# A change to a kernel

A Trainium2 kernel in raw Bass. Each change is traced through the code before it is run; then its result is given, and at the end why.

## The inputs

From the reference program:

~~~python
kernel_name = 'mk_cond_seq_d2_seqx_r8_5b48ae'
~~~

The reference program's inputs, by name, type and shape:

~~~text
x: float32 [32, 128, 128]
cond_1024: float32 [32, 128]
mask_BxSxSx11_ik0: int32 [32, 128, 128, 11]
L0_cond_W_mod: float32 [128, 768]
L0_cond_b_mod: float32 [768]
L0_cond_W_qkv: float32 [128, 3072]
L0_cond_W_out: float32 [1024, 128]
L0_cond_b_out: float32 [128]
L0_cond_W1: float32 [128, 512]
L0_cond_b1: float32 [512]
L0_cond_W2: float32 [512, 128]
L0_cond_b2: float32 [128]
L1_cond_W_self: float32 [128, 256]
L1_cond_b_self: float32 [128]
L1_cond_w_bias: float32 [11]
L1_cond_b_bias: float32 []
L1_cond_Wq: float32 [2, 128, 128]
L1_cond_bq: float32 [2, 128]
L1_cond_Wk: float32 [2, 128, 128]
L1_cond_bk: float32 [2, 128]
L1_cond_Wout: float32 [2, 16, 8, 128]
L1_cond_bout: float32 [2, 128]
~~~

## The kernel

This version passes the check below. Parts that the changes do not touch are left out, as marked.

~~~python
import numpy as np
import concourse.bass as bass
from concourse import mybir
from contextlib import ExitStack
B, T, D = 32, 128, 128
PAIRS = B // 2
HEADS, DH = 16, 64
INNER = HEADS * DH
CHUNKS = INNER // 128
MLP = 512
MCH = MLP // 128
EPS = 1e-5
QSCALE = DH ** -0.5
NG = 20
L = 11
GH, GD = 16, 8
GSCALE = float(GD) ** -0.5
NEG = -9000000000000000.0
COLS = 8
BM = 2 * NG
ROWCH = B * NG // 128
# ... lines 22 to 27 left out
class Kept:
    pass
# ... lines 30 to 32 left out
        self.parts = parts
class Step:
    def __init__(self, half, par):
        self.half, self.par, self.n = half, par, half * 2 + par
def zero_wait(eng, s, value):
    if not isinstance(value, int) or value > 0:
        eng.wait_ge(s, value)
KEPT = 12
def setup_phase(nc, g, a, ctx):
    def sb(name, shape, dt=F32):
        return ctx.enter_context(nc.sbuf_tensor(name, shape, dt))
    def sem(name):
        return ctx.enter_context(nc.semaphore(name))
# ... lines 46 to 102 left out
    def gpsimd(pool):
        pool.memset(g.ident[:], 0.0).then_inc(ident_steps, 1)
        pool.wait_ge(ident_steps, 1)
        pool.affine_select(out=g.ident[:], in_=g.ident[:], compare_op=ALU.not_equal, fill=1.0, base=0,
                           pattern=[[-1, 128]], channel_multiplier=1).then_inc(ident_steps, 1)
        small = [(b2T[:], a["b2T"]), (b_outT[:], a["b_out"].rearrange("(p o) -> p o", o=1))]
        for dst, src in small:
            pool.dma_start(dst, src).then_inc(small_loaded, 16)
# ... lines 111 to 115 left out
    def scalar(act):
        act.wait_ge(cond_loaded, 16)
        act.activation(sigT[:], cT[:], ACT.Exp, scale=-1.0).then_inc(sig_exp, 1)
# ... lines 119 to 132 left out
    def save_columns(dve, part):
        dve.wait_ge(cols_ready, 1)
        dve.wait_ge(b_modT_loaded, 16)
        for n, j in list(enumerate(COL_OF))[part]:
# ... lines 137 to 164 left out
    def multiply_identity(pe, count):
        for n in range(count):
            pe.matmul(g.bank[2][:, 0:128], g.ident[:], g.ident[:], start=True, stop=True)
    def tensor(pe):
        pe.wait_ge(ident_steps, 2)
        multiply_identity(pe, WARM)
        pe.wait_ge(silu_steps, 3)
        pe.wait_ge(wmod_loaded, 16)
        for n, j in enumerate(COL_OF):
            last = pe.matmul(col_ps[:, n, :], w_mod[:, j, :], siluT[:], start=True, stop=True)
        last.then_inc(cols_ready, 1)
# ... lines 176 to 178 left out
    def wait_high(pe, steps):
        pe.wait_ge(hi_ready, steps)
# ... lines 181 to 188 left out
def edge_phase(nc, g, ctx):
    def sem(name):
        return ctx.enter_context(nc.semaphore(name))
    TS = T // PAIRS
    CELLS = BM + ROWCH * TS
    raw = g.early[:, 0:CELLS * L].bitcast(I32).rearrange("p (r l) -> p r l", l=L)
    val = g.early[:, CELLS * L:2 * CELLS * L].rearrange("p (r l) -> p r l", l=L)
    off = g.early[:, 0:PAIRS * BM]
# ... lines 197 to 201 left out
    sums_turned = sem("e_sums_turned")
# ... lines 203 to 206 left out
    LOADS = 1 + ROWCH
    def sums_of(i, which):
        at = bass.ds(i * TS, TS) if not isinstance(i, int) else slice(i * TS, i * TS + TS)
        return g.sums[:, which].rearrange("p (j t) -> p j t", j=CELLS // TS)[:, :, at]
    def load(sp, i):
        toks = bass.ds(i * TS, TS) if not isinstance(i, int) else slice(i * TS, i * TS + TS)
        sp.dma_start(raw[:, 0:BM, :].rearrange("p r l -> p (r l)"),
                     adj_p[i][:, :, 0:NG, :].rearrange("b t m l -> t b (m l)")).then_inc(cells_loaded, 16)
        for c in range(ROWCH):
            dst = raw[:, BM + c * TS:BM + c * TS + TS, :].rearrange("p t l -> p (t l)")
# ... lines 217 to 228 left out
                           ALU.mult).then_inc(cells_weighted, 1)
    def sum_labels(dve, i):
        dve.wait_ge(cells_weighted, i + 1)
# ... lines 232 to 243 stand in the diff
        dve.tensor_scalar(off, g.sums[:, 0, first], 0.0, NEG, ALU.is_le, ALU.mult).then_inc(off_made, 1)
        dve.wait_ge(off_made, 1)
        dve.scalar_tensor_tensor(out=off, in0=g.sums[:, 1, first], scalar=g.b_bias[:], in1=off,
                                 op0=ALU.add, op1=ALU.add).then_inc(off_made, 1)
        dve.wait_ge(off_made, 2)
        dve.tensor_copy(g.sums[:, 0, first].rearrange("p (i j k) -> p i j k", i=PAIRS, k=TS),
                        off.rearrange("p (j i k) -> p i j k", i=PAIRS, k=TS)).then_inc(g.edges_made, 1)
    def make_turned_bias(dve):
        first = slice(0, PAIRS * BM)
        by_row = lambda t, m: t.rearrange("p (r m) -> p r m", m=m)
        from_rows = lambda bank: [(by_row(bank[:, 0:4 * T], MAIN), slice(0, MAIN)),
                                  (by_row(bank[:, 4 * T:5 * T], REST), slice(MAIN, NG))]
        dve.wait_ge(g.edges_made, 1)
        dve.wait_ge(sums_turned, 1)
        for src, at in from_rows(g.bank[0]):
# ... lines 259 to 264 stand in the diff
                                            op1=ALU.add)
        last.then_inc(g.edges_made, 1)
    return Programs(load=load, wait_raw_free=wait_raw_free, cast=cast, sum_cells=sum_cells, weigh=weigh, sum_labels=sum_labels,
                    turn_sums=turn_sums, make_bias=make_bias,
                    make_turned_bias=make_turned_bias)
def attention_phase(nc, g, ctx, setup, ffn, graph, edges):
    def sb(name, shape, dt=F32):
        return ctx.enter_context(nc.sbuf_tensor(name, shape, dt))
    def sem(name):
        return ctx.enter_context(nc.semaphore(name))
    x_in = sb("x_in", [128, 2, D])
    x_res = sb("x_res", [128, 2, D])
    gate_cols = sb("gate_cols", [128, 2, 2])
# ... lines 278 to 296 left out
    s_ps = [g.bank[n][:].rearrange("p (e j k) -> p e j k", e=2, j=4) for n in range(2)]
    t_ps = [g.bank[2][:, 512 * n:512 * n + 512] for n in range(2)]
    proj_ps = [g.bank[3][:, 512 * n:512 * n + 512] for n in range(2)]
    last_pT = [pT, g.wide[:, CHUNKS * 2 * T:CHUNKS * 2 * T + 8 * T].rearrange("p (m t) -> p m t", m=8)]
    last_ps = [t_ps[0], proj_ps[0]]
    TURNED, WEIGHTED = (1, 2, 5, 6), (3, 4, 7, 8)
# ... lines 303 to 313 left out
    gate_cols_ready = sem("gate_cols_ready")
# ... lines 315 to 317 left out
    gated = sem("gated")
# ... lines 319 to 340 left out
    def wait_saved(eng, i, k):
        eng.wait_ge(proj_saved[k % 2], task_count(i, k))
    def wait_bank(eng, i, k):
        zero_wait(eng, proj_saved[k % 2], task_count(i, k) - 1)
    def more(i, k):
        return not isinstance(i, int) or 0 <= i + k < PAIRS
    LAST = PAIRS - 1
    def run_bodies(eng, body, last_body):
        body(0)
        body(1)
        with eng.Fori(2, PAIRS - 2) as i:
            body(i)
        body(PAIRS - 2)
        last_body()
    def load_x(eng, i):
        eng.dma_start(x_in[:], g.x_p[i]).then_inc(x_loaded, 16)
    def load_residual(eng, i):
        eng.dma_start(x_res[:], g.x_p[i]).then_inc(residual_loaded, 16)
    def sync(sp):
        def body(i):
# ... lines 361 to 367 left out
            if more(i, 1):
                edges.parts["wait_raw_free"](sp, i + 1)
                edges.parts["load"](sp, i + 1)
# ... lines 371 to 379 left out
        edges.parts["load"](sp, 0)
# ... lines 381 to 383 left out
        run_bodies(sp, body, last_body)
# ... lines 385 to 427 left out
    def tensor(pe):
        def turn_x(i):
            pe.wait_ge(xhat_ready, i * 2 + 4)
            wait_bank(pe, i, XT)
            for b in range(2):
                last = pe.transpose(proj_ps[0][:, b * T:b * T + T], xhat[:, b, :], g.ident[:])
            last.then_inc(proj_full[0], 1)
        def project_qk(i, k, parts=(None, None)):
            c = (QK0 + QK1).index(k)
            wait_bank(pe, i, k)
            for which in range(2):
                dst = proj_ps[k % 2][:, which * 256:which * 256 + 256]
                cols = slice(which * INNER + c * 128, which * INNER + c * 128 + 128)
                if parts[which] is not None:
                    setup.parts["wait_high"](pe, parts[which] + 1)
                pe.matmul(dst, g.wq_hi[:, cols], xT_hi[:], start=True, stop=False)
                pe.matmul(dst, g.wq_hi[:, cols], xT_lo[:], start=False, stop=False)
                if parts[which] is not None:
                    pe.wait_ge(g.part_split[parts[which]], 1)
# ... lines 447 to 508 left out
        def turn_back(i):
            pe.wait_ge(gated, i)
            for b in range(2):
                last = pe.transpose(proj_ps[1][:, (2 + b) * T:(3 + b) * T], gatedT[:, b, :], g.ident[:])
            last.then_inc(turned_back, 1)
# ... lines 514 to 713 left out
    def vector(dve):
# ... lines 715 to 741 left out
        def row_max(i, unit):
            par = unit % 2
            dve.wait_ge(scores_ready, i * 4 + (unit + 1))
            dve.tensor_reduce(out=neg_max[:, par, :].rearrange("p (e j) -> p e j", e=2), in_=s_ps[par],
                              op=ALU.max, axis=AX.X, negate=True).then_inc(max_ready, 1)
# ... lines 747 to 766 left out
        def gate(i):
            dve.tensor_copy(gate_cols[:], g.modT[:, bass.ds(i * 2 - 2, 2), 6:8]
                            if not isinstance(i, int) else g.modT[:, 2 * i - 2:2 * i, 6:8]
                            ).then_inc(gate_cols_ready, 1)
            dve.wait_ge(gate_cols_ready, i)
# ... lines 772 to 775 left out
            last.then_inc(gated, 1)
        def residual(i):
            dve.wait_ge(residual_loaded, i * 16)
            if not isinstance(i, int) or i > 1:
                dve.wait_ge(x1_stored, (i - 1) * 16)
            dve.wait_ge(turned_back, i)
            flat = lambda t: t[:].rearrange("p b f -> p (b f)")
            dve.tensor_tensor(flat(x1), proj_ps[1][:, 2 * T:4 * T], flat(x_res), ALU.add).then_inc(proj_saved[1], 1)
        def body(i):
# ... lines 785 to 815 left out
            if nxt:
                row_max(i, 5)
# ... lines 818 to 822 left out
        def save_last(unit, grp):
            count = LAST * 4 + (unit + 1) if grp else LAST * 8 + TURNED[unit]
            dve.wait_ge(turn_full[grp], count)
# ... lines 826 to 837 left out
        def last_body():
            invert_sums(LAST, 1)
            ffn.parts["moments_first"](dve)
            row_max(LAST, 2)
            save_last(0, 0)
            save_last(0, 1)
            row_max(LAST, 3)
# ... lines 845 to 849 left out
            gate(LAST)
            save_last_oT(0)
            residual(LAST)
# ... lines 853 to 855 left out
            edges.parts["sum_cells"](dve, LAST)
# ... lines 857 to 859 left out
            gate(PAIRS)
            residual(PAIRS)
# ... lines 862 to 864 left out
        def save_first(k, dst):
            dve.wait_ge(proj_full[k % 2], task_count(-1, k))
            dve.tensor_copy(dst, proj_ps[k % 2]).then_inc(proj_saved[k % 2], 1)
        part = setup.parts
        part["make_silu"](dve)
# ... lines 870 to 873 left out
        part["save_columns"](dve, slice(0, 2))
        part["wait_first_columns"](dve)
        modulate(-1)
        part["split"](dve, 0)
        part["save_columns"](dve, slice(2, 6))
        for k in range(2, 4):
            part["split"](dve, k)
        part["save_rows"](dve)
        part["split"](dve, 4)
        ln_moments(1)
        row_max(0, 0)
        dve.wait_ge(ln_stats_made, 6)
        ln_aggregate()
        save_first(V0[0], v[:, 0, 0:512])
        part["split"](dve, 5)
        row_max(0, 1)
        save_first(QK1[2], qk[:, (QK0 + QK1).index(QK1[2])].rearrange("p w b t -> p (w b t)"))
        invert_sums(0, 0)
        ln_apply(1)
        save_first(V0[1], v[:, 1, 0:512])
        part["split_w1"](dve)
        run_bodies(dve, body, last_body)
# ... lines 896 to 900 left out
def step_from(s, k):
    return Step(s.half + (s.par + k) // 2, (s.par + k) % 2)
def more(s, k):
    return not isinstance(s.n, int) or 0 <= s.n + k < PAIRS
def at(s, n):
    return isinstance(s.n, int) and s.n == n
def ffn_phase(nc, g, ctx, graph, edges):
    def sb(name, shape, dt=F32):
        return ctx.enter_context(nc.sbuf_tensor(name, shape, dt))
    def sem(name):
        return ctx.enter_context(nc.semaphore(name))
# ... lines 912 to 923 left out
    gate_cols = sb("f_gate_cols", [128, 2, 2, COLS])
# ... lines 925 to 930 left out
    hid_ps = [g.bank[n][:].rearrange("p (c t) -> p c t", c=MCH) for n in range(2)]
    first_turn_ps, next_turn_ps = g.bank[0][:, 0:2 * T], g.bank[2][:, 0:2 * T]
    back_ps = g.bank[2][:, 512:512 + 2 * D]
    out_ps = [g.bank[3][:, 512 * n:512 * n + 2 * T] for n in range(2)]
    x_loaded, res_loaded = sems("f_x_loaded"), sems("f_res_loaded")
    x2_stored = g.x2_stored
# ... lines 937 to 943 left out
    gate_cols_ready = sem("f_gate_cols_ready")
    turned = sem("f_turned")
    modulated = sem("f_modulated")
    xT_split = sem("f_xT_split")
    hid_full = sem("f_hid_full")
    gelu_done = sem("f_gelu_done")
    out_full = sem("f_out_full")
    gated = sem("f_gated")
# ... lines 952 to 967 stand in the diff
        def load_x(s):
            sp.dma_start(x_in[:, s.par], g.x1_p[s.n]).then_inc(x_loaded[s.par], 16)
        def body(s):
            if more(s, 4):
                sp.wait_ge(xhat_ready, step_from(s, 2).n * 2 + 2)
                if at(step_from(s, 4), PAIRS - 1):
                    sp.wait_ge(g.x1_stored, PAIRS * 16)
                load_x(step_from(s, 4))
        if first:
            sp.wait_ge(g.x1_stored, 2 * 16)
            load_x(Step(0, 0))
            load_x(Step(0, 1))
            return
# ... lines 981 to 987 stand in the diff
        def rstd_of(s):
            pool.wait_ge(meanvar_made, s.n * 2 + 2)
            pool.tensor_tensor(rstd[:], meanvar[:, :, 1], ln_const[:, 0], ALU.add).then_inc(var_eps, 1)
            pool.wait_ge(var_eps, s.n + 1)
            pool.tensor_tensor(rstd[:], rstd[:], ln_const[:, 1], ALU.pow).then_inc(rstd_made, 1)
        def store(s):
            pool.wait_ge(x2_ready, s.n + 1)
            pool.dma_start(g.x2_p[s.n], x2[:, s.par]).then_inc(x2_stored[s.par], 16)
        def body(s):
            if more(s, 2) and not at(s, -1):
                rstd_of(step_from(s, 2))
            if more(s, -2):
                store(step_from(s, -2))
                if more(s, 0):
                    if at(s, PAIRS - 1):
                        pool.wait_ge(g.x1_stored, PAIRS * 16)
                    load_res(s)
        if part == "second":
            rstd_of(Step(0, 1))
            return
        if part == "first":
# ... lines 1009 to 1011 left out
            rstd_of(Step(0, 0))
            return
# ... lines 1014 to 1020 stand in the diff
            zero_wait(pe, modulated, s.n)
            for b in range(2):
                last = pe.transpose(turn_ps(s)[:, b * T:b * T + T], xhat[:, b, :], g.ident[:])
            last.then_inc(turned, 1)
        def hidden(s, first):
            if first == 0:
                pe.wait_ge(xT_split, s.n * 2 + 2)
            for c in range(first, first + 2):
                dst, cols = hid_ps[s.par][:, c, :], slice(c * 128, c * 128 + 128)
                pe.matmul(dst, g.w1_hi[:, cols], xT_hi[:], start=True, stop=False)
                pe.matmul(dst, g.w1_hi[:, cols], xT_lo[:], start=False, stop=False)
                last = pe.matmul(dst, g.w1_lo[:, cols], xT_hi[:], start=False, stop=True)
            last.then_inc(hid_full, 1)
        def output(s):
            pe.wait_ge(gelu_done, s.n * 4 + 4)
            zero_wait(pe, gated, s.n - 1)
            for c in range(MCH):
                last = pe.matmul(out_ps[s.par], g.w2[:, c, :], hT[:, s.par, c, :],
                                 start=(c == 0), stop=(c == MCH - 1))
            last.then_inc(out_full, 1)
        def turn_back(s):
            pe.wait_ge(gated, s.n + 1)
            zero_wait(pe, x2_ready, s.n)
            for b in range(2):
                last = pe.transpose(back_ps[:, b * D:b * D + D], gatedT[:, b, :], g.ident[:])
            last.then_inc(turned_back, 1)
        def body(s):
            if more(s, 0):
                hidden(s, 0)
            if more(s, 1):
# ... lines 1051 to 1060 stand in the diff
                output(step_from(s, -1))
# ... lines 1062 to 1074 stand in the diff
    def scalar(act, first=False):
        def gelu(s, first):
            act.wait_ge(hid_full, s.n * 2 + (first // 2 + 1))
            for c in range(first, first + 2):
                act.activation(hT[:, s.par, c, :], hid_ps[s.par][:, c, :], ACT.Gelu,
                               bias=g.b1T[:, c:c + 1]).then_inc(gelu_done, 1)
        def modulate(s):
# ... lines 1082 to 1087 left out
            last.then_inc(modulated, 1)
        def gate(s):
            act.wait_ge(gate_cols_ready, s.n + 1)
            act.wait_ge(out_full, s.n + 1)
            zero_wait(act, turned_back, s.n)
            for b in range(2):
                last = act.activation(gatedT[:, b, :], out_ps[s.par][:, b * T:b * T + T], ACT.Identity,
                                      scale=gate_cols[:, s.par, b, 4:5], bias=gate_cols[:, s.par, b, 5:6])
            last.then_inc(gated, 1)
        def body(s):
            if more(s, 0):
                gelu(s, 0)
            if more(s, 1):
# ... lines 1101 to 1114 stand in the diff
            for b in range(2):
                dve.bn_stats(stats[:, b, :], x_in[:, s.par, b, :]).then_inc(stats_made, 1)
            dve.wait_ge(stats_made, s.n * 2 + 2)
# ... lines 1118 to 1125 left out
        def copy_cols(dst, s, ready):
            at = bass.ds(s.n * 2, 2) if not isinstance(s.n, int) else slice(2 * s.n, 2 * s.n + 2)
            dve.tensor_copy(dst[:, s.par], g.modT[:, at, :]).then_inc(ready, 1)
        def split(s):
            flat = xT[:].rearrange("p b t -> p (b t)")
            dve.wait_ge(modulated, s.n + 1)
# ... lines 1132 to 1135 left out
        def residual(s):
            flat = lambda t: t[:, s.par].rearrange("p b f -> p (b f)")
            dve.wait_ge(res_loaded[s.par], s.half * 16 + 16)
            zero_wait(dve, x2_stored[s.par], s.half * 16)
            dve.wait_ge(turned_back, s.n + 1)
            dve.tensor_tensor(flat(x2), back_ps, flat(x_res), ALU.add).then_inc(x2_ready, 1)
        def sum_rows(s):
            at = bass.ds(s.n * 2, 2) if not isinstance(s.n, int) else slice(2 * s.n, 2 * s.n + 2)
            dve.wait_ge(x2_ready, s.n + 1)
            dve.reduce_sum(g.row_sums[:, at], x2[:, s.par], AX.X).then_inc(g.rows_summed, 1)
        def body(s):
            if more(s, 2) and not at(s, -1):
                moments(step_from(s, 2))
            if more(s, 1) and not at(s, 0):
                copy_cols(mod_cols, step_from(s, 1), mod_cols_ready)
            if more(s, -1):
                copy_cols(gate_cols, step_from(s, -1), gate_cols_ready)
            if more(s, -2):
                residual(step_from(s, -2))
            if more(s, 1):
                split(step_from(s, 1))
            if more(s, -2):
                sum_rows(step_from(s, -2))
            if more(s, 2):
# ... lines 1160 to 1165 stand in the diff
        if part == "normalise":
            normalise(Step(0, 0))
            copy_cols(mod_cols, Step(0, 0), mod_cols_ready)
            moments(Step(0, 1))
            return
        if part == "split":
            split(Step(0, 0))
# ... lines 1173 to 1179 stand in the diff
                    turn_first=lambda pe: tensor(pe, True), modulate_first=lambda act: scalar(act, True),
                    split_first=lambda dve: vector(dve, "split"), moments_first=lambda dve: vector(dve, "moments"),
                    normalise_first=lambda dve: vector(dve, "normalise"),
                    load_gelu=lambda act: load_table(act, ACT.Gelu, tables_loaded))
def graph_phase(nc, g, ctx, edges):
    def sb(name, shape, dt=F32):
        return ctx.enter_context(nc.sbuf_tensor(name, shape, dt))
    def sem(name):
        return ctx.enter_context(nc.semaphore(name))
    def sems(name):
        return [sem(f"{name}{n}") for n in range(2)]
    HC = 128 // NG
    KC = HC * NG
    GCH = -(-GH // HC)
# ... lines 1194 to 1206 left out
    kT = sb("g_kT", [128, 2, 2, NG])
# ... lines 1208 to 1213 left out
    wT = sb("g_wT", [KC, 2, GCH, T])
    r_sum = sb("g_r_sum", [128, 2, 2, GH])
    o = g.late_outputs[:].rearrange("p (s b d f) -> p s b d f", s=2, b=2, d=2)
    o_sum = sb("g_o_sum", [128, 2, D])
# ... lines 1218 to 1226 stand in the diff
    x_loaded, res_loaded, q_row_loaded = sems("g_x_loaded"), sems("g_res_loaded"), sems("g_q_row_loaded")
    y_stored = sems("g_y_stored")
    nonzero_ready = sem("g_nonzero_ready")
# ... lines 1230 to 1234 left out
    q_full, q_saved = sem("g_q_full"), sem("g_q_saved")
    k_full, k_saved = sem("g_k_full"), sem("g_k_saved")
# ... lines 1237 to 1248 left out
    o_ready = sem("g_o_ready")
    o_added = sem("g_o_added")
    y_ready = sem("g_y_ready")
# ... lines 1252 to 1268 stand in the diff
    def mask_values(pool):
        pool.memset(v_mask[:], 1.0).then_inc(mask_steps, 1)
        pool.wait_ge(mask_steps, 1)
        steps = 1
        for c in range(GCH):
            heads = min(HC, GH - c * HC)
            part = v_mask[:, c * HC:c * HC + heads, :]
            for base, mult, step_h in ((0, 1, -NG), (NG - 1, -1, NG)):
                pool.affine_select(out=part, in_=part, compare_op=ALU.is_ge, fill=0.0, base=base,
                                   pattern=[[step_h, heads], [0, GD]], channel_multiplier=mult
                                   ).then_inc(mask_steps, 1)
                steps += 1
                pool.wait_ge(mask_steps, steps)
    def set_constants(dve):
        dve.wait_ge(g.kept_loaded, KEPT * 16)
        dve.wait_ge(mask_steps, 1 + 2 * GCH)
# ... lines 1285 to 1291 left out
        dve.tensor_tensor(b_gsum[:], b_gsum[:], g.b_self[:], ALU.add).then_inc(consts_set, 1)
    def sync(sp):
# ... lines 1294 to 1299 left out
        def store(s):
            sp.wait_ge(y_ready, s.n + 1)
            sp.dma_start(g.out_p[s.n], y[:, s.par]).then_inc(y_stored[s.par], 16)
        def body(s):
            if more(s, 4):
                done = step_from(s, 2)
                sp.wait_ge(self_saved, done.n + 1)
                load(step_from(s, 4))
            if more(s, -1):
                store(step_from(s, -1))
                if more(s, 1):
                    load_res(step_from(s, 1))
        for n in range(2):
            sp.wait_ge(g.x2_stored[n], 16)
# ... lines 1314 to 1326 stand in the diff
            pool.tensor_tensor(k_block[:, s.par, b], g.blockmask[:].rearrange("p (h m) -> p h m", h=GH).unsqueeze(1)
                               .broadcast_to([128, 2, GH, NG]),
                               kT[:, :, b, :].unsqueeze(2).broadcast_to([128, 2, GH, NG]),
                               ALU.mult).then_inc(k_block_ready, 1)
# ... lines 1331 to 1336 left out
        def add_output_bias(s):
            zero_wait(pool, o_added, s.n * 2 - 2)
            pool.wait_ge(self_saved, s.n + 1)
            pool.tensor_tensor(self_b[:, s.par], self_nat[:, s.par],
                               b_gsum[:].unsqueeze(1).broadcast_to([128, 2, D]), ALU.add).then_inc(self_b_ready, 1)
        def body(s):
            if more(s, -1):
                sum_outputs(step_from(s, -1))
            if more(s, 1):
                add_output_bias(step_from(s, 1))
# ... lines 1347 to 1359 stand in the diff
        def self_features(s):
            pe.wait_ge(xT_saved, s.n + 1)
            zero_wait(pe, q_saved, s.n)
            for b in range(2):
                last = pe.matmul(turns_ps[:, b * D:b * D + D], xT[:, b * T:b * T + T], g.w_self[:, 0, :],
                                 start=True, stop=True)
            last.then_inc(self_full, 1)
        def turn_self(s):
            pe.wait_ge(self_saved, s.n + 1)
            for b in range(2):
                last = pe.transpose(turns_ps[:, b * T:b * T + T], self_nat[:, s.par, b, :], g.ident[:])
            last.then_inc(selfT_full, 1)
        def keys(s):
# ... lines 1373 to 1383 stand in the diff
                                 selfT[:].rearrange("p b t -> p (b t)"), start=True, stop=True)
            last.then_inc(q_full, 1)
        def values(s, b):
# ... lines 1387 to 1390 left out
        def affinity(s, b):
            if b == 0:
                pe.wait_ge(q_saved, s.n + 1)
            pe.wait_ge(k_block_ready, unit_count(s, b))
            zero_wait(pe, shifted, unit_count(s, b) - 2)
            for d in range(2):
                last = pe.matmul(aff_ps[b][:, d].rearrange("p h m -> p (h m)"), qT[:, d, b, :],
                                 k_block[:, s.par, b, d].rearrange("p h m -> p (h m)"), start=True, stop=True)
            last.then_inc(aff_full, 1)
        def turn_w(s, b):
            pe.wait_ge(exp_done, unit_count(s, b))
            if b == 0 and more(s, 1):
                pe.wait_ge(k_saved, s.n + 2)
            for d in range(2):
                zero_wait(pe, wT_saved[d], unit_count(s, b) - 1)
                flat = w[:, b, d].rearrange("p h m -> p (h m)")
                for c in range(GCH):
                    rows = min(KC, HM - c * KC)
                    last = pe.transpose(wT_ps[d][0:rows, c * T:c * T + T], flat[:, c * KC:c * KC + rows],
                                        g.ident[:])
                last.then_inc(wT_full[d], 1)
        def weights_v(s, b):
            pe.wait_ge(v_saved, unit_count(s, b))
            for d in range(2):
                pe.wait_ge(wT_saved[d], unit_count(s, b))
                for c in range(GCH):
# ... lines 1417 to 1423 left out
        def body(s):
# ... lines 1425 to 1428 left out
            if nxt:
                affinity(step_from(s, 1), 0)
            if second and not at(s, -2):
# ... lines 1432 to 1434 left out
            if second and not at(s, -2):
                turn_self(step_from(s, 2))
            if here:
                turn_w(s, 1)
            if more(s, 3):
                turn_x(step_from(s, 3))
            if here:
                values(s, 1)
            if nxt:
                affinity(step_from(s, 1), 1)
            if second:
                keys(step_from(s, 2))
# ... lines 1447 to 1464 stand in the diff
        def save_selfT(s):
            act.wait_ge(selfT_full, s.n + 1)
            zero_wait(act, kv6_ready, s.n)
            act.activation(selfT[:].rearrange("p b t -> p (b t)"), turns_ps[:, 0:2 * T], ACT.Identity,
                           bias=g.b_selfT[:]).then_inc(selfT_saved, 1)
        def copy_keys(s):
            act.wait_ge(selfT_saved, s.n + 1)
            zero_wait(act, v_full, unit_count(step_from(s, -2), 1))
            act.activation(kvT6[:, s.par], selfT[:, :, 0:NG].unsqueeze(2).broadcast_to([128, 2, HC, NG]),
                           ACT.Copy).then_inc(kv6_ready, 1)
        def save_q(s):
            act.wait_ge(q_full, s.n + 1)
            for d in range(2):
                last = act.activation(qT[:, d].rearrange("p b t -> p (b t)"), turns_ps[:, d * 2 * T:d * 2 * T + 2 * T],
                                      ACT.Identity, bias=q_bias[:, d:d + 1], scale=GSCALE)
            last.then_inc(q_saved, 1)
        def save_k(s):
# ... lines 1482 to 1488 stand in the diff
            act.wait_ge(shifted, unit_count(s, b))
            flat = w[:, b].rearrange("p d h m -> p (d h m)")
            act.activation(flat, flat, ACT.Exp).then_inc(exp_done, 1)
        def save_wT(s, b):
            for d in range(2):
                act.wait_ge(wT_full[d], unit_count(s, b))
                full_rows = HM // KC
                act.activation(wT[:, d, 0:full_rows, :].rearrange("p c t -> p (c t)"),
                               wT_ps[d][0:KC, 0:full_rows * T], ACT.Copy)
                rest = HM - full_rows * KC
                act.activation(wT[0:rest, d, full_rows, :], wT_ps[d][0:rest, full_rows * T:GCH * T],
                               ACT.Copy).then_inc(wT_saved[d], 1)
        def body(s):
            here, nxt, second = more(s, 0), more(s, 1), more(s, 2)
            if here:
                save_wT(s, 0)
                weights(s, 1)
            if second and not at(s, -2):
                save_selfT(step_from(s, 2))
            if here:
                save_wT(s, 1)
            if more(s, 3):
                save_xT(step_from(s, 3))
            if nxt:
                weights(step_from(s, 1), 0)
            if second:
# ... lines 1515 to 1528 stand in the diff
            dve.tensor_scalar(nonzero[:], g.row_sums[:, at], 0.0, None, ALU.not_equal).then_inc(nonzero_ready, 1)
        def save_self(s):
            dve.wait_ge(nonzero_ready, s.n + 1)
# ... lines 1532 to 1534 left out
            for b in range(2):
                last = dve.scalar_tensor_tensor(out=self_nat[:, s.par, b, :], in0=q_row[:, s.par, b, :],
                                                scalar=nonzero[:, b:b + 1], in1=turns_ps[:, b * D:b * D + D],
# ... lines 1538 to 1543 left out
        def add_bias(s, b):
            dve.wait_ge(aff_full, unit_count(s, b))
            dve.tensor_tensor(aff_ps[b], aff_ps[b],
                              g.sums[:, :, bias_at(s, b)].unsqueeze(2)
                              .broadcast_to([128, 2, GH, NG]),
                              ALU.add).then_inc(biased, 1)
        by_head = lambda t: t.rearrange("p (d h) -> p d h", d=2)
        def row_max(s, b):
            dve.wait_ge(biased, unit_count(s, b))
            dve.reduce_max(by_head(w_max[:, b]), aff_ps[b], AX.X).then_inc(max_ready, 1)
        def shift_scores(s, b):
            dve.wait_ge(max_ready, unit_count(s, b))
            dve.tensor_tensor(w[:, b], aff_ps[b], by_head(w_max[:, b]).unsqueeze(3).broadcast_to([128, 2, GH, NG]),
                              ALU.subtract).then_inc(shifted, 1)
# ... lines 1558 to 1572 left out
        def body(s):
            here, nxt, second = more(s, 0), more(s, 1), more(s, 2)
            if here:
                add_bias(s, 1)
# ... lines 1577 to 1579 left out
            if here:
                row_max(s, 1)
                save_v(s, 0)
                shift_scores(s, 1)
            if second and not at(s, -2):
                save_self(step_from(s, 2))
            if nxt:
                add_bias(step_from(s, 1), 0)
# ... lines 1588 to 1590 left out
            if nxt:
                row_max(step_from(s, 1), 0)
            if here:
                save_v(s, 1)
            if nxt:
                shift_scores(step_from(s, 1), 0)
            if more(s, -1):
# ... lines 1598 to 1616 stand in the diff
            return ctx.enter_context(nc.sbuf_tensor(name, shape, dt))
        g = Kept()
        g.rows_d = nc.dram_tensor("rows_scratch", (B, D), F32, kind="Internal").ap()
# ... lines 1620 to 1626 left out
        g.ident = sb("ident", [128, 128])
# ... lines 1628 to 1646 left out
        g.gqk_w = sb("gqk_w", [128, 4, D])
# ... lines 1648 to 1658 left out
        g.x2_stored = [ctx.enter_context(nc.semaphore(f"x2_stored{n}")) for n in range(2)]
        g.early = sb("early", [128, 3 * INNER])
        g.sums = sb("edge_sums", [128, 2, PAIRS * BM + ROWCH * T])
        g.edges_made = ctx.enter_context(nc.semaphore("edges_made"))
        g.wide = sb("wide", [128, CHUNKS * 2 * 2 * T])
        g.bank = [ctx.enter_context(nc.psum_tensor(f"banks{n}", [128, 1024], F32)) for n in range(4)]
        setup = setup_phase(nc, g, a, ctx)
        edges = edge_phase(nc, g, ctx)
        graph = graph_phase(nc, g, ctx, edges)
        ffn = ffn_phase(nc, g, ctx, graph, edges)
        attention = attention_phase(nc, g, ctx, setup, ffn, graph, edges)
        with nc.Block() as block:
            @block.sync
            def _(sp):
                attention.sync(sp)
                ffn.sync(sp, attention.parts["store_last_x1"])
                graph.sync(sp)
            @block.gpsimd
            def _(pool):
                attention.gpsimd(pool)
                ffn.gpsimd(pool)
                graph.gpsimd(pool)
            @block.tensor
            def _(pe):
                attention.tensor(pe)
                ffn.tensor(pe)
                graph.tensor(pe)
            @block.scalar
            def _(act):
                attention.scalar(act)
                ffn.scalar(act)
                graph.scalar(act)
            @block.vector
            def _(dve):
                attention.vector(dve)
                ffn.vector(dve)
                graph.vector(dve)
# ... lines 1696 to 1728 left out
~~~

## The check

Each version is built for the chip and then run in the instruction-level simulator with its race detector on. The run must end, and the outputs must be finite and agree with the reference within bounds. A version can fail by a data race, a semaphore race, a deadlock, NaN or inf, wrong values, a read of memory that it has not written, or a refusal by the build. The simulator fills memory that was never written with NaN and refuses most reads of bytes that still belong to an earlier tile. The race detector takes semaphore waits and drains, with what follows from them, as order. Queue order serves between TensorE's matmuls and transposes, except in the row-tile case below; on another engine it does not order a compute instruction's write after an earlier compute instruction's read, whatever the distance. It also counts as data races, when nothing orders them, two engines on one PSUM bank and 32-partition quadrant, reads included; two matmuls from different row tiles of one tiling mode into one bank and quadrant; and two Pool instructions in which different Q7 cores both read or both write the same 16 partitions, the cores being counted from each operand's start partition. A wait on an engine's compute instruction covers its earlier compute instructions. Most reads of SBUF or PSUM bytes last written under another tensor's name are refused, padding included.

## Change 1, to the kernel above

~~~diff
--- before.py
+++ after.py
@@ -232,12 +232,11 @@
         dve.reduce_sum(sums_of(i, 1), val.rearrange("p (j k) l -> p j k l", k=TS), AX.X).then_inc(labels_summed, 1)
     def wait_raw_free(sp, i):
         sp.wait_ge(cells_cast, i)
-    def turn_sums(pe):
+    def turn_sums(pe, which):
         pe.wait_ge(labels_summed, PAIRS)
-        for which in range(2):
-            for c in range(ROWCH):
-                last = pe.transpose(g.bank[which][:, c * T:c * T + T],
-                                    g.sums[:, which, PAIRS * BM + c * T:PAIRS * BM + c * T + T], g.ident[:])
+        for c in range(ROWCH):
+            last = pe.transpose(g.bank[which][:, c * T:c * T + T],
+                                g.sums[:, which, PAIRS * BM + c * T:PAIRS * BM + c * T + T], g.ident[:])
         last.then_inc(sums_turned, 1)
     def make_bias(dve):
         first = slice(0, PAIRS * BM)
@@ -259,6 +258,7 @@
             last = dve.tensor_scalar(by_row(off, NG)[:, :, at], src, 0.0, NEG, ALU.is_le, ALU.mult)
         last.then_inc(off_made, 1)
         dve.wait_ge(off_made, 3)
+        dve.wait_ge(sums_turned, 2)
         for src, at in from_rows(g.bank[1]):
             last = dve.scalar_tensor_tensor(out=by_row(g.sums[:, 1, first], NG)[:, :, at], in0=src,
                                             scalar=g.b_bias[:], in1=by_row(off, NG)[:, :, at], op0=ALU.add,
@@ -952,16 +952,15 @@
     turned_back = sem("f_turned_back")
     x2_ready = sem("f_x2_ready")
     tables_loaded = sem("f_tables_loaded")
-    def run_bodies(eng, body, start_graph, start=0):
+    def run_bodies(eng, body, start=0, stop=PAIRS + 2):
         for n in range(start, 4):
             body(Step(n // 2, n % 2))
         with eng.Fori(2, PAIRS // 2 - 3) as r:
             body(Step(r, 0))
             body(Step(r, 1))
-        for n in range(PAIRS - 6, PAIRS + 2):
-            if n == PAIRS + 1 and start_graph:
-                start_graph(eng)
+        for n in range(PAIRS - 6, stop):
             body(Step(n // 2, n % 2))
+    pair = lambda n: Step(n // 2, n % 2)
     def turn_ps(s):
         return first_turn_ps if at(s, 0) else next_turn_ps
     def sync(sp, store_last_x1=None, first=False):
@@ -981,7 +980,7 @@
         sp.wait_ge(g.x1_stored, (PAIRS - 1) * 16)
         body(Step(-1, 0))
         store_last_x1(sp)
-        run_bodies(sp, body, None, start=-1)
+        run_bodies(sp, body, start=-1)
     def gpsimd(pool, part=None):
         def load_res(s):
             pool.dma_start(x_res[:, s.par], g.x1_p[s.n]).then_inc(res_loaded[s.par], 16)
@@ -1014,7 +1013,15 @@
         pool.wait_ge(g.x1_stored, (PAIRS - 1) * 16)
         load_res(Step(0, 0))
         load_res(Step(0, 1))
-        run_bodies(pool, body, None)
+        run_bodies(pool, body, stop=PAIRS)
+        begin = graph.parts["pool_steps"](pool)
+        begin.block_keys(pair(0), 0)
+        begin.block_keys(pair(0), 1)
+        begin.add_output_bias(pair(0))
+        store(pair(PAIRS - 2))
+        store(pair(PAIRS - 1))
+        begin.block_keys(pair(1), 0)
+        begin.block_keys(pair(1), 1)
     def tensor(pe, first=False):
         def turn(s):
             pe.wait_ge(xhat_ready, s.n * 2 + 2)
@@ -1051,10 +1058,6 @@
                 turn(step_from(s, 1))
             if more(s, 0):
                 hidden(s, 2)
-            if at(s, PAIRS):
-                output(step_from(s, -1))
-                turn_back(step_from(s, -2))
-                return
             if more(s, -2):
                 turn_back(step_from(s, -2))
             if more(s, -1):
@@ -1062,13 +1065,37 @@
         if first:
             turn(Step(0, 0))
             return
-        def start_graph(pe):
-            pe.wait_ge(gated, PAIRS - 1)
-            graph.parts["turn_first"](pe)
-            pe.wait_ge(gelu_done, PAIRS * 4)
-            edges.parts["turn_sums"](pe)
-            graph.parts["features_first"](pe)
-        run_bodies(pe, body, start_graph)
+        run_bodies(pe, body, stop=PAIRS - 1)
+        begin = graph.parts["tensor_steps"](pe)
+        pe.wait_ge(modulated, PAIRS)
+        begin.turn_x(pair(0))
+        hidden(pair(PAIRS - 1), 0)
+        begin.self_features(pair(0))
+        hidden(pair(PAIRS - 1), 2)
+        turn_back(pair(PAIRS - 3))
+        begin.turn_self(pair(0))
+        pe.wait_ge(gelu_done, (PAIRS - 1) * 4)
+        edges.parts["turn_sums"](pe, 0)
+        pe.wait_ge(gelu_done, PAIRS * 4)
+        edges.parts["turn_sums"](pe, 1)
+        pe.wait_ge(x2_ready, PAIRS - 2)
+        begin.keys(pair(0))
+        begin.queries(pair(0))
+        output(pair(PAIRS - 2))
+        begin.turn_x(pair(1))
+        pe.wait_ge(g.edges_made, 2)
+        begin.affinity(pair(0), 0)
+        begin.self_features(pair(1))
+        output(pair(PAIRS - 1))
+        begin.wait_keys(1)
+        turn_back(pair(PAIRS - 2))
+        begin.turn_self(pair(1))
+        begin.turn_x(pair(2))
+        turn_back(pair(PAIRS - 1))
+        begin.affinity(pair(0), 1)
+        begin.keys(pair(1))
+        begin.queries(pair(1))
+        pe.wait_ge(x2_ready, PAIRS)
     def load_table(act, func, inc):
         act.wait_ge(g.kept_loaded, KEPT * 16)
         act.activation(table_seen[:], g.b1T[:, 0:1], func).then_inc(inc, 1)
@@ -1101,14 +1128,32 @@
                 modulate(step_from(s, 1))
             if more(s, 0):
                 gelu(s, 2)
-            if at(s, PAIRS - 1):
-                load_table(act, ACT.Exp, tables_loaded)
+            if at(s, PAIRS - 2):
+                begin.save_xT(pair(0))
             if more(s, -1):
                 gate(step_from(s, -1))
         if first:
             modulate(Step(0, 0))
             return
-        run_bodies(act, body, graph.parts["save_first"])
+        begin = graph.parts["scalar_steps"](act)
+        run_bodies(act, body, stop=PAIRS - 1)
+        gelu(pair(PAIRS - 1), 0)
+        gelu(pair(PAIRS - 1), 2)
+        begin.save_selfT(pair(0))
+        begin.save_k(pair(0))
+        begin.wait_constants()
+        begin.save_q(pair(0))
+        begin.copy_keys(pair(0))
+        gate(pair(PAIRS - 2))
+        begin.save_xT(pair(1))
+        load_table(act, ACT.Exp, tables_loaded)
+        gate(pair(PAIRS - 1))
+        begin.save_selfT(pair(1))
+        begin.weights(pair(0), 0)
+        begin.save_xT(pair(2))
+        begin.save_k(pair(1))
+        begin.save_q(pair(1))
+        begin.copy_keys(pair(1))
     def vector(dve, part=None):
         def moments(s):
             dve.wait_ge(x_loaded[s.par], s.half * 16 + 16)
@@ -1160,6 +1205,8 @@
                 normalise(step_from(s, 2))
             if at(s, 1):
                 edges.parts["sum_labels"](dve, PAIRS - 1)
+            if at(s, PAIRS - 6):
+                edges.parts["make_bias"](dve)
         if part == "moments":
             moments(Step(0, 0))
             return
@@ -1173,7 +1220,26 @@
             normalise(Step(0, 1))
             copy_cols(mod_cols, Step(0, 1), mod_cols_ready)
             return
-        run_bodies(dve, body, graph.parts["self_first"])
+        run_bodies(dve, body, stop=PAIRS - 1)
+        begin = graph.parts["vector_steps"](dve)
+        copy_cols(gate_cols, pair(PAIRS - 2), gate_cols_ready)
+        begin.find_nonzero(pair(0))
+        begin.save_self(pair(0))
+        residual(pair(PAIRS - 3))
+        sum_rows(pair(PAIRS - 3))
+        copy_cols(gate_cols, pair(PAIRS - 1), gate_cols_ready)
+        edges.parts["make_turned_bias"](dve)
+        begin.find_nonzero(pair(1))
+        dve.wait_ge(g.edges_made, 2)
+        begin.add_bias(pair(0), 0)
+        begin.save_self(pair(1))
+        begin.row_max(pair(0), 0)
+        begin.shift_scores(pair(0), 0)
+        residual(pair(PAIRS - 2))
+        sum_rows(pair(PAIRS - 2))
+        residual(pair(PAIRS - 1))
+        sum_rows(pair(PAIRS - 1))
+        begin.find_nonzero(pair(2))
     return Programs(sync=sync, gpsimd=gpsimd, tensor=tensor, scalar=scalar, vector=vector,
                     rstd_first=lambda pool: gpsimd(pool, "first"), rstd_second=lambda pool: gpsimd(pool, "second"),
                     load_first=lambda sp: sync(sp, first=True),
@@ -1218,9 +1284,9 @@
     y = sb("g_y", [128, 2, 2, D])
     aff_ps = [g.bank[n][:].rearrange("p (d c) -> p d c", d=2)[:, :, 0:HM]
               .rearrange("p d (h m) -> p d h m", h=GH) for n in range(2)]
-    wT_ps = [g.bank[2][:, 512 * n:512 * n + GCH * T] for n in range(2)]
-    k_ps = g.bank[2][:, GCH * T:GCH * T + 2 * BM]
-    turns_ps = g.bank[3][:, 0:512]
+    wT_ps = [g.bank[3][:, 0:GCH * T], g.bank[2][:, 512:512 + GCH * T]]
+    first_k_ps, next_k_ps = g.bank[2][:, 768:768 + 2 * BM], g.bank[3][:, GCH * T:GCH * T + 2 * BM]
+    turns_ps = g.bank[2][:, 0:512]
     vo_ps = g.bank[3][:, 512:1024]
     v_ps = vo_ps[0:KC, 0:2 * GH * GD].rearrange("p (d h v) -> p d h v", d=2, h=GH)
     out_ps = vo_ps[:, 0:2 * GH * GW].rearrange("p (d h v) -> p d h v", d=2, h=GH)
@@ -1252,17 +1318,17 @@
     consts_set = sem("g_consts_set")
     mask_steps = sem("g_mask_steps")
     def run_bodies(eng, body):
-        for n in range(-1, 4):
+        for n in range(4):
             body(Step(n // 2, n % 2))
         with eng.Fori(2, PAIRS // 2 - 2) as r:
             body(Step(r, 0))
             body(Step(r, 1))
         for n in range(PAIRS - 4, PAIRS + 1):
             body(Step(n // 2, n % 2))
+    def k_ps(s):
+        return first_k_ps if at(s, 0) else next_k_ps
     def unit_count(s, b):
         return s.n * 2 + (b + 1)
-    zero = Step(0, 0)
-    first_step = Step(-1, 0)
     def bias_at(s, b):
         at = s.n * BM + b * NG
         return slice(at, at + NG) if isinstance(s.n, int) else bass.ds(at, NG)
@@ -1314,13 +1380,16 @@
             load(Step(0, n))
         for n in range(2):
             load_res(Step(0, n))
+        sp.wait_ge(g.x2_stored[0], 2 * 16)
+        body(Step(-1, 0))
+        sp.wait_ge(g.x2_stored[1], 2 * 16)
+        body(Step(-1, 1))
         for n in range(2):
             sp.wait_ge(g.x2_stored[n], PAIRS // 2 * 16)
-        body(first_step)
         run_bodies(sp, body)
         for n in range(2):
             sp.wait_ge(y_stored[n], PAIRS // 2 * 16)
-    def gpsimd(pool):
+    def gpsimd(pool, steps=False):
         def block_keys(s, b):
             if b == 0:
                 pool.wait_ge(k_saved, s.n + 1)
@@ -1347,13 +1416,18 @@
             if more(s, 2):
                 block_keys(step_from(s, 2), 0)
                 block_keys(step_from(s, 2), 1)
-        pool.wait_ge(consts_set, 1)
-        body(first_step)
+        if steps:
+            pool.wait_ge(consts_set, 1)
+            begin = Kept()
+            begin.block_keys, begin.add_output_bias = block_keys, add_output_bias
+            return begin
         run_bodies(pool, body)
-    def tensor(pe, part=None):
+    def tensor(pe, steps=False):
         def turn_x(s):
             pe.wait_ge(x_loaded[s.par], s.half * 16 + 16)
             zero_wait(pe, selfT_saved, s.n)
+            if at(s, 1):
+                pe.wait_ge(q_saved, 1)
             for b in range(2):
                 last = pe.transpose(turns_ps[:, b * T:b * T + T], x_in[:, s.par, b, :], g.ident[:])
             last.then_inc(xT_full, 1)
@@ -1373,11 +1447,11 @@
             pe.wait_ge(selfT_saved, s.n + 1)
             zero_wait(pe, wT_saved[0], unit_count(step_from(s, -2), 1))
             for d in range(2):
-                last = pe.matmul(k_ps[:, d * BM:d * BM + BM], g.gqk_w[:, 2 + d, :],
+                last = pe.matmul(k_ps(s)[:, d * BM:d * BM + BM], g.gqk_w[:, 2 + d, :],
                                  selfT[:, :, 0:NG], start=True, stop=True)
             last.then_inc(k_full, 1)
         def queries(s):
-            if more(s, 1):
+            if more(s, 1) and not at(s, 0):
                 pe.wait_ge(xT_saved, s.n + 2)
             for d in range(2):
                 last = pe.matmul(turns_ps[:, d * 2 * T:d * 2 * T + 2 * T], g.gqk_w[:, d, :],
@@ -1447,18 +1521,14 @@
                 queries(step_from(s, 2))
             if here:
                 weights_v(s, 1)
-        if part == "turn":
-            turn_x(zero)
-            return
-        if part == "features":
-            self_features(zero)
-            return
-        turn_self(zero)
-        pe.wait_ge(consts_set, 1)
-        body(first_step)
-        pe.wait_ge(g.edges_made, 2)
+        if steps:
+            begin = Kept()
+            begin.turn_x, begin.self_features, begin.turn_self = turn_x, self_features, turn_self
+            begin.keys, begin.queries, begin.affinity = keys, queries, affinity
+            begin.wait_keys = lambda count: pe.wait_ge(k_saved, count)
+            return begin
         run_bodies(pe, body)
-    def scalar(act, first=False):
+    def scalar(act, steps=False):
         def save_xT(s):
             act.wait_ge(xT_full, s.n + 1)
             act.activation(xT[:], turns_ps[:, 0:2 * T], ACT.Copy).then_inc(xT_saved, 1)
@@ -1482,7 +1552,7 @@
             zero_wait(act, k_block_ready, s.n * 2)
             act.wait_ge(k_full, s.n + 1)
             for d in range(2):
-                last = act.activation(kT[:, d].rearrange("p b m -> p (b m)"), k_ps[:, d * BM:d * BM + BM],
+                last = act.activation(kT[:, d].rearrange("p b m -> p (b m)"), k_ps(s)[:, d * BM:d * BM + BM],
                                       ACT.Identity, bias=g.gqk_b[:, 2 + d:3 + d])
             last.then_inc(k_saved, 1)
         def weights(s, b):
@@ -1515,14 +1585,14 @@
                 save_k(step_from(s, 2))
                 save_q(step_from(s, 2))
                 copy_keys(step_from(s, 2))
-        if first:
-            save_xT(zero)
-            return
-        save_selfT(zero)
-        act.wait_ge(consts_set, 1)
-        body(first_step)
+        if steps:
+            begin = Kept()
+            begin.save_xT, begin.save_selfT, begin.copy_keys = save_xT, save_selfT, copy_keys
+            begin.save_k, begin.save_q, begin.weights = save_k, save_q, weights
+            begin.wait_constants = lambda: act.wait_ge(consts_set, 1)
+            return begin
         run_bodies(act, body)
-    def vector(dve, first=False):
+    def vector(dve, steps=False):
         def find_nonzero(s):
             at = bass.ds(s.n * 2, 2) if not isinstance(s.n, int) else slice(2 * s.n, 2 * s.n + 2)
             dve.wait_ge(g.rows_summed, s.n + 1)
@@ -1598,19 +1668,17 @@
                 finish(step_from(s, -1))
             if more(s, 3):
                 find_nonzero(step_from(s, 3))
-        if first:
-            find_nonzero(zero)
-            edges.parts["make_bias"](dve)
-            save_self(zero)
-            edges.parts["make_turned_bias"](dve)
-            return
-        dve.wait_ge(g.edges_made, 2)
-        body(first_step)
+        if steps:
+            begin = Kept()
+            begin.save_self, begin.add_bias, begin.row_max = save_self, add_bias, row_max
+            begin.shift_scores = shift_scores
+            begin.find_nonzero = find_nonzero
+            return begin
         run_bodies(dve, body)
     return Programs(sync=sync, gpsimd=gpsimd, tensor=tensor, scalar=scalar, vector=vector, mask_values=mask_values,
                     set_constants=set_constants,
-                    turn_first=lambda pe: tensor(pe, "turn"), features_first=lambda pe: tensor(pe, "features"),
-                    save_first=lambda act: scalar(act, True), self_first=lambda dve: vector(dve, True))
+                    pool_steps=lambda pool: gpsimd(pool, True), tensor_steps=lambda pe: tensor(pe, True),
+                    scalar_steps=lambda act: scalar(act, True), vector_steps=lambda dve: vector(dve, True))
 def build(nc, a):
     with ExitStack() as ctx:
         def sb(name, shape, dt=F32):
~~~

### Trace

1. Hunks in order, with PAIRS=16.
- `turn_sums(pe, which)`: one `g.bank[which]` and one `sums_turned` per call.
- `make_turned_bias`: adds `sums_turned, 2` before reading bank[1].
- ffn `run_bodies`: `stop` replaces `start_graph`; `pair` is new.
- ffn sync: call form only.
- ffn gpsimd: stops at 16, then block_keys, bias and stores.
- ffn tensor: bodies to 14, then a hand-written interleaving.
- ffn scalar: `save_xT(0)` in body 14, then a tail.
- ffn vector: `make_bias` in body 10, then a tail.
- graph PSUM: turns_ps to bank[2][0:512], wT_ps[0] to bank[3][0:384], k_ps split in two.
- graph run_bodies: starts at 0.
- graph sync: two early bodies behind `x2_stored` 32.
- graph gpsimd/tensor/scalar/vector: return step functions; `k_ps(s)`; extra waits in `turn_x` and `queries`.

2. Coverage of moved work. Old ffn bodies 15 to 17 gave PE hidden(15), turn_back(13..15), output(14,15); ACT gelu(15), load_table, gate(14,15); DVE gate columns 14 and 15, residual and sum_rows 13..15; Pool's bodies 16 and 17 gave store(14,15). Each occurs once in the tails. Old graph bodies -2 and -1 gave PE turn_x(1), keys(0), queries(0), then affinity(0,0), self_features(1), turn_self(1), turn_x(2), affinity(0,1), keys(1), queries(1). All are present. ACT, Pool and DVE match for the printed lines. DVE 1577-1579 and 1588-1590 are left out, so any action there at n=-1 cannot be checked.

3. PSUM geometry. Each g.bank is two physical banks: bank[2] is 4,5 and bank[3] is 6,7. HC=6, KC=120, GCH=3, so wT is 384 columns. wT_ps[1] is bank[2][512:896], first_k_ps 768:848 (bank 5), next_k_ps bank[3][384:464] (bank 6). None of these regions crosses a physical bank. In steady state the old pairing of wT_ps[0] with k is kept; only the physical bank is swapped with turns_ps.

4. Does turn_x(0) hit bank 4 while ACT modulates 15? `pe.wait_ge(modulated, PAIRS)` precedes it. ACT `save_xT(0)` is after modulate(15) in body 14, so there is no cycle: PE needs only x_loaded[0]=16, which SP issues after x2_stored=16. self_features(0) waits xT_saved 1, and turn_self(0) waits self_saved 1. Bank 4 is closed here.

5. Can ACT stall in body 14 before gate(13)? PE before turn_x(0) needs gated 13 (gate(12), body 13), x2_ready 12 and gelu_done 56. These are all earlier. turn_back(13) then waits gated 14, from gate(13), which needs out_full 14 and turned_back 13, already issued. There is no cycle.

6. turn_sums(0) writes bank[0] columns 0:640, physical 0 and 1. hid_ps[0] was last used by pair 14; gelu_done 60 closes it. turn_sums(1) writes bank[1] after gelu_done 64. labels_summed 16 comes from DVE body 1. DVE reads bank[0] after sums_turned 1, while PE does not write bank[0]; DVE reads bank[1] after sums_turned 2. Closed.

7. make_bias in DVE body 10: 10 is an unrolled int (Fori covers 4..9). Its edges_made reaches 1, and make_turned_bias waits 1, so off and sums are ordered. Whether g.early[0:640] is used by a ffn buffer in left-out lines is not visible.

8. Bank 5, the riskiest area. keys(0) writes first_k_ps; DVE residual(13) read back_ps in that bank. `pe.wait_ge(x2_ready, PAIRS - 2)` = 14 is residual(13) completed. ACT save_k(0) reads it while PE could run turn_back(14); `begin.wait_keys(1)` stands before it. residual(14) waits turned_back 15, later than that. wT_ps[1] is written in graph body 0 only after `pe.wait_ge(x2_ready, PAIRS)`. Closed on every side.

9. queries(0) writes all of bank 4 without an xT_saved wait; ACT's last read there was save_selfT(0), and keys(0) waited selfT_saved 1. turn_x(1) then waits `q_saved, 1`, closing ACT's save_q read. self_features(1) waits xT_saved 2; turn_self(1) waits self_saved 2; turn_x(2) waits selfT_saved 2; queries(1) waits xT_saved 3.

10. Banks 6 and 7. output(14) writes bank 6 after gated 13. keys(1) writes next_k_ps in bank 6; gate(14) read it, and turn_back(14) already waited gated 15. output(15) waits gated 14. turn_w(0,0) into bank 6 waits k_saved 2. values use bank 7 after gated 16 (turn_back(15)). Closed.

11. Deadlock around the k and Pool chain. Pool body 15 stores 13 (x2_ready 14), then block_keys(0) waits k_saved 1. ACT save_k(0) needs k_full 1, which needs x2_ready 14 and selfT_saved 1, both reachable. affinity(0,0) needs k_block_ready 1, q_saved 1 and edges_made 2; DVE reaches edges_made 2 before waiting on aff_full 1. store(14) needs x2_ready 15: residual(14) needs turned_back 15, which PE reaches after output(15) and k_saved 1. block_keys(1) waits k_saved 2; save_k(1) waits k_block_ready 2, already given. ACT gate(15) needs turned_back 15, before PE turn_self(1). No cycle.

12. DVE write-after-read on `nonzero`: save_self(0) reads, find_nonzero(1) writes. Between them DVE waits sums_turned 1, which PE gives after turn_self(0) waited self_saved 1. find_nonzero(2) follows residual(15), whose turned_back 16 is after turn_self(1) waited self_saved 2. Closed. x2 slots: turn_back(15) waits x2_ready 15, covering sum_rows(13). gate_cols slot 1 for pair 15 follows turned_back 14, hence gated 14. Closed.

13. SBUF single buffers: save_xT(1) overwrites xT after xT_full 2, later than self_features(0). save_q(1) overwrites qT after q_full 2, which follows affinity(0,1). save_selfT(1) waits kv6_ready 1, and selfT_full 2 follows queries(0). Closed.

14. The PE lost its `consts_set` wait. Does it read constants? keys and queries read g.gqk_w; PE orders after ACT (which waited kept_loaded in load_table) and after DVE through self_saved. A DVE wait covers earlier DVE work, set_constants included if it was issued earlier; its call site is left out. ACT and Pool keep the wait.

15. SP: x2_stored[0]≥32 means pairs 0 and 2 stored; residual(4) waits for 32 before store(4) can exist, so no foreign increment fills it. body(-2) waits self_saved 1 and loads pair 2; body(-1) likewise loads pair 3. Pair 4 onward follows the full count 128. SP holds nothing the ffn tail needs.

16. Names: `begin` in scalar's body is a closure set before run_bodies; `by_head`, `pair` and `k_ps` exist before use. `turn_sums` has no other printed caller.

17. No fault is found in the printed lines. The riskiest access is keys(0) and save_k(0) in bank 5 beside back_ps, closed by x2_ready 14 and `wait_keys(1)`. Residual risk is SBUF sharing in left-out allocations, now that graph buffers are written before ffn ends. The forecast is a pass.

Verdict before the run: it passes the check (chance of passing: 79 in 100).

### Result

The version passed the check.

## Why change 1 passed

A near version failed with a data race:

~~~text
PsumBankConflict: PSUM bank conflict (core 0): PE WRITE(banks2) and the earlier DVE READ(banks2) both use PSUM bank 5, partitions 0-31, and nothing orders them: the earlier instruction is DVE instruction #846 and engine PE is only synchronized with DVE instructions through #844.
Prior Instruction I-5209 : DVE TensorTensor wait:S[f_turned_back]>=16 out=[dt.float32@f_x2_set+256:[[512, 128], [1, 256]]] in=[dt.float32@banks2_set+512:[[1024, 128], [1, 256]], dt.float32@f_x_res_set+256:[[512, 128], [1, 256]]] op=AluOpType.add  update:S[f_x2_ready]++1
[cut]
~~~

From that version to this one:

~~~diff
--- before.py
+++ after.py
@@ -1096,4 +1096,5 @@
         begin.keys(pair(1))
         begin.queries(pair(1))
+        pe.wait_ge(x2_ready, PAIRS)
     def load_table(act, func, inc):
         act.wait_ge(g.kept_loaded, KEPT * 16)
~~~

The easiest place to break is PSUM bank 5. It holds `back_ps` (`g.bank[2][:, 512:512 + 2 * D]`) and `wT_ps[1]` (`g.bank[2][:, 512:512 + GCH * T]`). DVE `residual(pair(PAIRS - 1))` reads `back_ps` after `f_turned_back` 16, and PE soon writes `wT_ps[1]` in graph `turn_w` of pair 0.

The waits inside `turn_w` do not cover that read. `exp_done` leads back on DVE only to `shift_scores(pair(0), 0)`, which DVE issues before the last two residuals, and `k_saved` 2 leads back to PE's own `keys(pair(1))`, which has waited for no more than `x2_ready` 15. PE's last `turn_back` waits `x2_ready` 15, the residual of pair 14. The closing `pe.wait_ge(x2_ready, PAIRS)` raises this to 16, which the last residual posts when it completes.

The near version lacks only that line. Its message names DVE #846, a TensorTensor waiting on `f_turned_back` 16, against a PE write in bank 5, with PE synchronized through #844. #844 is likely the residual of pair 14, and the PE write likely `turn_w`; neither is named.

The deciding rule is in the check and the message: two engines on one bank and quadrant must be ordered, reads included. The PSUM page of the Trainium skill calls it a hardware error. Inside the tail, `x2_ready` 14 before `keys(0)` and `begin.wait_keys(1)` before `turn_back(14)` guard the same bank.

The trace in hindsight. The forecast was right. Step 8 decided it: it placed `wT_ps[1]` beside `back_ps` and closed it with `pe.wait_ge(x2_ready, PAIRS)`, the line the near version lacks.

Step 15 is false in "SP holds nothing the ffn tail needs". `begin.turn_x(pair(2))` waits `x_loaded[0]` 32, fed by SP's `body(Step(-1, 0))`. Had SP first waited for all x2 stores, PE would never reach `turn_back(pair(PAIRS - 1))`: a deadlock, not run. SP needs only `x2_stored[0]` 32 and `self_saved` 1 there, so no cycle forms. Step 11 missed this edge.

Step 1 is false where it lists an extra wait in `queries`: `and not at(s, 0)` removes the `xT_saved` wait for pair 0, as step 9 says, and only `turn_x` gains a wait.

Steps 2, 7 and 14 left doubts on unprinted lines: the DVE bodies, `g.early` sharing and the call site of `set_constants`. The pass settles them for the simulator.

To carry over. When one phase's start is interleaved with another's tail and PSUM banks are reassigned, check for each bank that before each write, of either phase, its last earlier reader on another engine is covered by a wait. Also trace each load the interleaved steps need back to the queue that issues it.
